# A change to a kernel

A Trainium2 kernel in raw Bass. Each change is traced through the code before it is run; then its result is given, and at the end why.

## The inputs

From the reference program:

~~~python
kernel_name = 'mk_macaron_d1_jaxref_r8_0da64a'
_drawn_inputs = setup_inputs
def setup_inputs(seed: int=0):
    np.random.seed(seed)
    _w = jnp.asarray
    def _L0_attn_setup():
        import jax, jax.numpy as jnp
        import numpy as np
        BATCH, SEQ, D_EMBED, N_HEADS, D_HEAD = (1, 256, 128, 16, 64)
        MASK_VAL = 10000000000.0
        key = jax.random.key(seed)
        ks = jax.random.split(key, 5)
        s = 1.0 / np.sqrt(D_EMBED).astype(np.float32)
        return {'x': jax.random.normal(ks[0], (BATCH, SEQ, D_EMBED), jnp.float32), 'W_Q': jax.random.normal(ks[1], (N_HEADS, D_HEAD, D_EMBED), jnp.float32) * s, 'W_K': jax.random.normal(ks[2], (N_HEADS, D_HEAD, D_EMBED), jnp.float32) * s, 'W_V': jax.random.normal(ks[3], (N_HEADS, D_HEAD, D_EMBED), jnp.float32) * s, 'W_O': jax.random.normal(ks[4], (N_HEADS, D_EMBED, D_HEAD), jnp.float32) * s}
    _L0_attn_in = _L0_attn_setup()
    def _L0_ffn_setup():
        import jax, jax.numpy as jnp
        import numpy as np
        NEG_INF = jnp.float32(-1000000000.0)
        def _router(x, Wr, br, top_k=2):
            logits = jnp.einsum('bsd,de->bse', x, Wr) + br
            _, top_idx = jax.lax.top_k(logits, top_k)
            num_experts = logits.shape[-1]
            mask = jnp.any(top_idx[..., None] == jnp.arange(num_experts), axis=-2)
            sparse_logits = jnp.where(mask, logits, NEG_INF)
            weights = jax.nn.softmax(sparse_logits, axis=-1)
            return (weights, top_idx, mask)
        key = jax.random.key(seed)
        ks = jax.random.split(key, 8)
        B, S, D, E, H = (4, 256, 128, 8, 512)
        sd = 1.0 / np.sqrt(D)
        sh = 1.0 / np.sqrt(H)
        x = jax.random.normal(ks[0], (B, S, D), dtype=jnp.float32)
        Wr = jax.random.normal(ks[1], (D, E), dtype=jnp.float32) * sd
        br = jnp.zeros((E,), dtype=jnp.float32)
        W1 = jax.random.normal(ks[2], (E, D, H), dtype=jnp.float32) * sd
        b1 = jnp.zeros((E, H), dtype=jnp.float32)
        W2 = jax.random.normal(ks[3], (E, H, D), dtype=jnp.float32) * sh
        b2 = jnp.zeros((E, D), dtype=jnp.float32)
        return {'x': x, 'Wr': Wr, 'br': br, 'W1': W1, 'b1': b1, 'W2': W2, 'b2': b2}
    _L0_ffn_in = _L0_ffn_setup()
    _d = {'L0_attn_x': _L0_attn_in['x'], 'L0_attn_W_Q': _L0_attn_in['W_Q'], 'L0_attn_W_K': _L0_attn_in['W_K'], 'L0_attn_W_V': _L0_attn_in['W_V'], 'L0_attn_W_O': _L0_attn_in['W_O'], 'L0_ffn_Wr': _L0_ffn_in['Wr'], 'L0_ffn_br': _L0_ffn_in['br'], 'L0_ffn_W1': _L0_ffn_in['W1'], 'L0_ffn_b1': _L0_ffn_in['b1'], 'L0_ffn_W2': _L0_ffn_in['W2'], 'L0_ffn_b2': _L0_ffn_in['b2']}
    _x0 = _d['L0_attn_x']
    _d['L0_attn_x'] = jax.random.normal(jax.random.fold_in(jax.random.key(seed), 1), (8, 512, 128), dtype=_x0.dtype)
    del _x0
    return _d
def setup_inputs(seed=0):
    import zlib
    import numpy as np
    out = dict(_drawn_inputs(seed))
    spreads = {'L0_ffn_br': (0.0, 0.1), 'L0_ffn_b1': (0.0, 0.1), 'L0_ffn_b2': (0.0, 0.1)}
    factors = {}
    for name, (base, spread) in spreads.items():
        noise = np.random.default_rng([zlib.crc32(name.encode()), seed]).standard_normal(out[name].shape)
        drawn = base * np.exp(spread * noise) if base else spread * noise
        out[name] = jnp.asarray(drawn.astype(out[name].dtype))
    for name, factor in factors.items():
        out[name] = (out[name] * factor).astype(out[name].dtype)
    return out
~~~

## The kernel

This version passes the check below. Parts that the changes do not touch are left out, as marked.

~~~python
import concourse.bass as bass
from concourse import mybir
from contextlib import ExitStack
def macaron_block_kernel(
    nc: bass.Bass,
    x: bass.AP,
    w_q: bass.AP,
    w_k: bass.AP,
    w_v: bass.AP,
    w_o: bass.AP,
    w_r: bass.AP,
    b_r: bass.AP,
# ... lines 13 to 17 left out
):
# ... lines 19 to 25 left out
    P = 128
    BATCH, SEQ, D = x.shape
    HEADS, DH, _ = w_q.shape
    TOKENS = BATCH * SEQ
    TILES = TOKENS // P
    QT = SEQ // P
    PAIRS = HEADS // 2
    STEPS = BATCH * PAIRS
    EXPERTS, _, HIDDEN = w_1.shape
    CHUNKS = HIDDEN // P
    TOP = 2
# ... lines 37 to 39 left out
    R = 2
    TS = R * P
    ROW = D + 16
    TOK, BEST, GATE1, STEP = range(D, D + 4)
    EARLY = 8
    NTS = [0, (TOP * TOKENS + EXPERTS * (TS - 1)) // TS]
# ... lines 46 to 49 left out
    SEEN = range(3, 7)
    ORDERED = whole_by(SEEN[-1])
    UNITS_LEFT = (TOP * TOKENS - EARLY * P + EXPERTS * (P - 1)) // P
# ... lines 53 to 59 stand in the diff
    RESULTS = [sum(P if h else TS for h in HALVES[:n]) for n in range(NTS[0] + 1)]
    assert TOP * 2 * SEQ - EXPERTS * (P - 1) > (EARLY - 1) * P and whole_by(SEEN[0]) > 0
    LANDED = {0: 2, EARLY: SEEN[0], **{EARLY + whole_by(b - 1): b for b in SEEN[1:]}, EARLY + ORDERED: BATCH}
    def half(f, n):
        return f == 0 and HALVES[n] == 1
    def halved(c):
# ... lines 66 to 71 stand in the diff
    U1 = 3
    TABLES = [[(0, EARLY, range(0, 2)), (EARLY, EARLY + ORDERED, range(2, SEEN[-1])), (EARLY + ORDERED, NTS[0], range(SEEN[-1], BATCH))],
              [(0, full_tiles(6), range(0, 6)), (full_tiles(6), full_tiles(7), range(6, 7)), (full_tiles(7), NTS[1], range(7, BATCH))]]
    TURNS = [(EARLY + 1, TABLES[0][2][0]), ()]
    FIRST_DONE = TABLES[0][2][0] + 2 * FIRST_NEEDED
# ... lines 77 to 87 stand in the diff
    with ctx:
        def sb(name, shape, dt=fp32):
            return ctx.enter_context(nc.sbuf_tensor(name, shape, dt))
        def sem(name):
            return ctx.enter_context(nc.semaphore(name))
        ident = sb("ident", [P, P])
        causal = sb("causal", [P, SEQ])
        before_bf = sb("before_bf", [P, P], bf16)
        ones_bf = sb("ones_bf", [P, P], bf16)
# ... lines 97 to 100 left out
        w2_sb = sb("w2_sb", [P, EXPERTS * CHUNKS * D])
        b1_t = sb("b1_t", [P, EXPERTS * CHUNKS])
# ... lines 103 to 110 stand in the diff
        class Lots:
            def __init__(self, name, columns):
# ... lines 113 to 118 left out
        xs = sb("xs", [P, TILES, D])
        lot = Lots("arena", 11776)
        xr0 = lot(TILES * ROW).rearrange("p (t d) -> p t d", t=TILES)
        b2g = [[lot(R * D).rearrange("p (r d) -> p r d", r=R) for i in range(4)]]
        lot.used = 0
        b2g.append([lot(R * D).rearrange("p (r d) -> p r d", r=R) for i in range(4)])
        lot.used = 0
# ... lines 126 to 136 left out
        lot = Lots("arena2", 4 * PAIRS * D + P)
# ... lines 138 to 140 left out
        lot.used = 0
        inv_bc = [lot(SEQ).rearrange("p (q t) -> p q t", t=QT) for i in range(2)]
# ... lines 143 to 148 stand in the diff
        neg_max = [sb(f"neg_max{i}", [P, 2, QT]) for i in range(2)]
# ... lines 150 to 153 left out
        mean = sb("mean", [P, TILES])
        half_var = sb("half_var", [P, TILES])
        rstd = sb("rstd", [P, TILES])
# ... lines 157 to 172 left out
        SPARE = EXPERTS * REGION
# ... lines 174 to 180 left out
        own = sb("own", [P, EXPERTS])
# ... lines 182 to 190 left out
        left = sb("left", [P, 1])
        grouped = sb("grouped", [P, 2, len(SEEN)])
        ranks = sb("ranks", [P, 2, len(SEEN)])
        group_bf = sb("group_bf", [P, len(SEEN)], bf16)
# ... lines 195 to 197 left out
        taken_bf = sb("taken_bf", [P, EXPERTS], bf16)
        own_taken = sb("own_taken", [P, EXPERTS])
        rank = sb("rank", [P, 1])
        kinds_bf = sb("kinds_bf", [P, 4], bf16)
        kinds = sb("kinds", [P, 4])
# ... lines 203 to 208 left out
        LAST = NTS[0] - EARLY - ORDERED
# ... lines 210 to 215 left out
        there_bf = sb("there_bf", [P, 1], bf16)
        chosen = sb("chosen", [P, 1])
# ... lines 218 to 239 left out
        w1_hi, w1_lo = ([a[0][:, :] for a in pair] for pair in ((q_hi, k_hi), (q_lo, k_lo)))
# ... lines 241 to 246 left out
        x_slots = [nc.dram_tensor(f"x_slots{f}", [SPARE + TS, ROW], fp32).ap() for f in range(2)]
# ... lines 248 to 251 left out
        psum = ctx.enter_context(nc.psum_tensor("psum", [P, 8, 512], fp32))
        bank = [psum[:, i, :] for i in range(8)]
# ... lines 254 to 263 left out
        wt_ps, wt_hi_ready, wt_lo_ready = sem("wt_ps"), sem("wt_hi_ready"), sem("wt_lo_ready")
        bias_ps, bias_ready = sem("bias_ps"), sem("bias_ready")
        chain = sem("chain")
        norm_ready = sem("norm_ready")
# ... lines 268 to 278 left out
        x_lane = [sem(f"x_lane{i}") for i in range(UNDERWAY)]
# ... lines 280 to 297 stand in the diff
        row_taken = sem("row_taken")
        w1_hi_ready = sem("w1_hi_ready")
        w1_lo_ready = sem("w1_lo_ready")
        up_ps = sem("up_ps")
# ... lines 302 to 304 left out
        y_put = [sem(f"y_put{i}") for i in range(YRING)]
        y_stored = [sem(f"y_stored{i}") for i in range(YRING)]
        found = sem("found")
# ... lines 308 to 313 stand in the diff
        xa_ready = sem("xa_ready")
# ... lines 315 to 336 left out
        def wait(engine, semaphore, value):
            if value > 0:
                engine.wait_ge(semaphore, value)
# ... lines 340 to 351 left out
        def tables(f, t):
            return f * len(TABLES[0]) + t + 1
# ... lines 354 to 367 left out
        SCATTERED = 16 * TOP * QT
# ... lines 369 to 373 left out
        XT_BANK, AUX = bank[2], bank[3]
        WT_BANKS = [bank[0], bank[1], bank[2]]
        LOGIT_BANKS = [bank[5], bank[2], bank[5]]
        H_BANKS = [(bank[0], bank[1]), (bank[4], bank[5])]
        Y_BANKS = [bank[6], bank[7]]
        RANKS0, FACTS0 = AUX[:, 0:64], AUX[:, 64:64 + 2 * LAST]
        TAKEN = bank[4][:, 256:256 + EXPERTS]
# ... lines 381 to 403 left out
        def _(sp):
            def blank_rows(f, row):
                rows = x_slots[f][bass.ds(row, TS), :].rearrange("(p r) d -> p (r d)", r=R)
# ... lines 407 to 419 left out
            def blank_ends(f, first, experts):
                _, values = nc.values_load_multi_w_load_instructions(
                    end_i[f][0:1, first:first + experts], engines=[mybir.EngineType.SP], min_val=0, max_val=SPARE - TS,
                    skip_runtime_bounds_check_because="an expert's rows end a tile before its region's end at the latest")
                for row in values:
                    blank_rows(f, row).then_inc(blanked[f], 16)
            known = {}
            def know(f, n):
                if starts_table(f, n):
                    sp.wait_ge(tabled, tables(f, table_of(f, n)))
                known[f, n] = number_of(mybir.EngineType.SP, row_i[f], n, SPARE), expert(mybir.EngineType.SP, f, n)
            def load_tile(f, n):
                c = FIRST[f] + n
# ... lines 433 to 447 stand in the diff
                        if f == 1:
                            blank_ends(1, 0, EXPERTS)
                        sp.wait_ge(blanked[f], 16 * (EXPERTS + 1))
                    if f == 1:
                        for b in TABLES[f][t][2]:
                            sp.wait_ge(x_put[b], SCATTERED)
                if f == 0 and n in LANDED:
# ... lines 455 to 465 stand in the diff
                sp.wait_ge(y_ready, n + 1)
                r = 1 if half(0, n) else R
                sp.dma_start(y_tiles[RESULTS[n]:RESULTS[n + 1], :].rearrange("(p r) d -> p r d", r=r), y_sb[n % YRING][:, 0:r, :]).then_inc(y_stored[n % YRING], 16)
            def spread_sums(i):
                par = i % 2
                sp.wait_ge(inv_ready, i + 1)
                sp.dma_start(inv_dram[par].rearrange("h q t -> q h t"), inv_sum[par][:, :, :]).then_inc(inv_stored, 16)
                sp.wait_ge(inv_stored, 16 * (i + 1))
# ... lines 474 to 482 left out
            for n in range(NTS[0] - BEHIND, NTS[0]):
# ... lines 484 to 490 stand in the diff
                    for j in range(YRING):
# ... lines 492 to 498 stand in the diff
            for b in range(NTS[1] - FETCH_AT, BATCH):
                fetch_results(b)
            sp.wait_ge(out_stored, 16 * BATCH)
        @block.gpsimd
        def _(pool):
            pool.memset(ident[:, :], 0.0).then_inc(ident_zero, 1)
# ... lines 505 to 556 left out
            def put(u, k, t, done):
                f = UNITS[u][0]
                at_tile = unit_tiles(u).start + t
                pool.indirect_dma_start(
# ... lines 561 to 567 stand in the diff
                pool.tensor_tensor(batch, batch, xc[b % 2], ALU.add).then_inc(joined, 1)
            def all_stored(tiles):
                for j in range(YRING):
                    pool.wait_ge(y_stored[j], stored(last_in_place(j, tiles)))
            def fetch(b, t, k, tiles):
# ... lines 573 to 579 stand in the diff
                    pool.indirect_dma_start(
                        out=y_rows[:, :], out_offset=bass.IndirectOffsetOnAxis(ap=y_tok[n % YRING][:, r:r + 1], axis=0),
                        in_=y_sb[n % YRING][:, r, :], in_offset=None).then_inc(y_put[n % YRING], 16)
            for u in range(U1):
                pool.wait_ge(routed, u + 1)
                for t in range(unit_tiles(u).stop - unit_tiles(u).start):
                    if t % QT == 0:
                        pool.wait_ge(xr_ready, UNITS[u][1][t // QT] + 1)
                    for k in range(TOP):
                        number_put = TOP * (unit_tiles(u).start + t) + k
                        wait(pool, x_lane[number_put % UNDERWAY], 16 * (number_put // UNDERWAY))
# ... lines 591 to 597 left out
            for i in range(STEPS):
# ... lines 599 to 601 left out
                    join(1)
# ... lines 603 to 609 stand in the diff
                if s == JOIN_STEP and b + 2 < BATCH:
# ... lines 611 to 617 left out
            for j in range(TOP * QT):
                if j == 2:
                    pool.wait_ge(z_ps, STEPS - 1)
# ... lines 621 to 633 left out
        def _(act):
# ... lines 635 to 637 left out
            def normalise(g):
                for t in range(g * QT, (g + 1) * QT):
                    ins = act.activation(xr0[:, t, 0:D], xs[:, t, :], ACT.Identity, bias=shift[:, t:t + 1], scale=rstd[:, t:t + 1])
                ins.then_inc(xr_ready, 1)
# ... lines 642 to 645 left out
            def take_gates(u):
                act.wait_ge(delta_ready, u + 1)
                width = unit_tiles(u).stop - unit_tiles(u).start
                act.activation(e_delta[:, 0:width], delta[:, 0:width], ACT.Exp).then_inc(exp_delta, 1)
            def take_weights(n):
                act.wait_ge(wt_ps, n + 1)
                cols = slice(n % 2 * 512, (n % 2 + 1) * 512)
                dst = (wq_hi, wk_hi, wv_hi, wo_t)[n // 2]
                act.activation(dst[:, cols], WT_BANKS[n % 3], ACT.Copy, scale=SCALE if n < 2 else 1.0).then_inc(wt_hi_ready, 1)
            def prepare_bias():
                act.wait_ge(bias_ps, 1)
                act.activation(b1_t[:, :], bank[5][:, 0:EXPERTS * CHUNKS], ACT.Copy).then_inc(bias_ready, 1)
            def take_for_attention(b, source):
                act.wait_ge(xat_ps, b + 1)
                act.activation(xn_hi[b % 2][:, :], source, ACT.Copy).then_inc(xn_hi_ready, 1)
            def high_w(f, n):
# ... lines 662 to 670 stand in the diff
                wait(act, up_ps, 2 * (c - 1))
                if half(f, n):
                    act.activation(xh[side(f, n)][:, :], XT_BANK[:, 0:P], ACT.Copy).then_inc(xg_hi_ready, 1)
                else:
                    act.activation(xg_hi[side(f, n)][:, :], XT_BANK[:, 0:TS], ACT.Copy).then_inc(xg_hi_ready, 1)
            def relu(f, n):
                c = FIRST[f] + n
                rows = P if half(f, n) else TS
                if starts_table(f, n):
                    act.wait_ge(tabled, tables(f, table_of(f, n)))
# ... lines 681 to 762 left out
            def normalise_unit(u):
                act.wait_ge(norm_ready, u + 1)
                for g in UNITS[u][1]:
                    normalise(g)
            def turned_rows(g):
                take_rows(g, bank[6 + g % 2])
# ... lines 769 to 793 stand in the diff
            experts(1)
            for b in range(BATCH):
                act.wait_ge(combined, b + 1)
                act.dma_start(batch_rows(out_rows, b), xs[:, b * QT:(b + 1) * QT, :]).then_inc(out_stored, 16)
        @block.vector
        def _(dve):
            chained = [0]
            def mark(ins):
                chained[0] += 1
                ins.then_inc(chain, 1)
                return chained[0]
            def after(step):
                dve.wait_ge(chain, step)
            def link(ins):
                after(mark(ins))
# ... lines 809 to 812 left out
            def finish(work):
                for _ in work:
                    pass
            def chain_of(first, then):
                yield from first
                yield from then
            def measure(tokens, col):
                for n in range(tokens.shape[1]):
                    ins = dve.bn_stats(bn[:, col + n, :], tokens[:, n, :])
                    if n + 1 == tokens.shape[1]:
                        step = mark(ins)
                    yield
                after(step)
            def moments(tiles):
# ... lines 827 to 864 left out
            def normalise(tokens, dst, col, ready):
                for n in range(tokens.shape[1]):
                    ins = dve.tensor_scalar(dst[:, n, 0:D], tokens[:, n, :], mean[:, col + n:col + n + 1],
                                            rstd[:, col + n:col + n + 1], ALU.subtract, ALU.mult)
                    if n % QT == QT - 1:
                        ins.then_inc(ready, 1)
                    yield
# ... lines 872 to 877 left out
            def take_logits(u, source):
                w = width(u)
                tiles = unit_tiles(u)
# ... lines 881 to 889 left out
            def choose(u):
                w = width(u)
                rows = rows_of(u)
# ... lines 893 to 917 left out
            def weigh(u):
                w = width(u)
                rows = rows_of(u)
                dve.wait_ge(exp_delta, u + 1)
                step = mark(dve.tensor_scalar(gate0[:, 0:w], e_delta[:, 0:w], 1.0, 2.0, ALU.add, ALU.mult))
                yield
                after(step)
                step = mark(dve.reciprocal(gate0[:, 0:w], gate0[:, 0:w]))
                yield
                after(step)
                step = mark(dve.tensor_tensor(rows[:, :, GATE1], gate0[:, 0:w], e_delta[:, 0:w], ALU.mult))
                yield
                after(step)
                step = mark(dve.tensor_tensor(rows[:, :, STEP], gate0[:, 0:w], rows[:, :, GATE1], ALU.subtract))
                yield
                after(step)
            def place_rows(u, source):
                f, batches = UNITS[u]
                w = width(u)
                rows = rows_of(u)
# ... lines 938 to 1050 left out
            def early_halves():
# ... lines 1052 to 1055 left out
                yield
                after(step)
# ... lines 1058 to 1071 stand in the diff
                step = mark(dve.scalar_tensor_tensor(out=chosen[:, :], in0=rank[:, :], scalar=float(EARLY), in1=there[:, :],
                                                     op0=ALU.is_lt, op1=ALU.mult))
                for i in range(2):
                    ins = dve.tensor_scalar(hits0[:, 0, i, 0:EARLY], tile_no[:, 0:EARLY], rank[:, 0:1], first_facts[:, 0, i:i + 1],
                                            ALU.is_equal, ALU.mult)
# ... lines 1077 to 1086 stand in the diff
                step = mark(dve.tensor_reduce(own_end[:, :], own_taken[:, :], AX.X, ALU.add))
# ... lines 1088 to 1097 left out
            def whole_tiles():
# ... lines 1099 to 1110 left out
                after(step)
                dve.tensor_copy(grouped[:, 1, :], unseen[:, 1:])
# ... lines 1113 to 1122 stand in the diff
                step = mark(dve.tensor_reduce(rank[:, :], ranks[:, :, :].rearrange("p k g -> p (k g)"), AX.X, ALU.add))
                yield
# ... lines 1125 to 1133 left out
            def last_tiles():
# ... lines 1135 to 1145 left out
                after(step)
# ... lines 1147 to 1160 stand in the diff
                after(step)
                dve.tensor_reduce(fulls[:, :], RANKS0[:, 36:38], AX.X, ALU.add)
# ... lines 1163 to 1195 left out
            def find_results(b):
                tiles = slice(b * QT, (b + 1) * QT)
# ... lines 1198 to 1232 left out
            def low_w(f, n):
                if half(f, n):
# ... lines 1235 to 1241 stand in the diff
                    return
                c = FIRST[f] + n
                dve.wait_ge(xg_hi_ready, c + 1)
                dve.tensor_tensor(xg_lo[side(f, n)][:, :], XT_BANK[:, 0:TS], xg_hi[side(f, n)][:, :].bitcast(fp32),
                                  ALU.subtract).then_inc(xg_lo_ready, 1)
            def take_row(f, n, work=()):
                c = FIRST[f] + n
                tall = 1 if half(f, n) else R
# ... lines 1250 to 1256 stand in the diff
                    dve.wait_ge(y_stored[n % YRING], stored(n - YRING))
                if f == 1 and n < YRING:
# ... lines 1259 to 1265 stand in the diff
                step = mark(dve.scalar_tensor_tensor(out=share[:, 0:tall], in0=row[:, :, BEST], scalar=key_n[f][:, n:n + 1],
                                                     in1=row[:, :, STEP], op0=ALU.is_equal, op1=ALU.mult))
# ... lines 1268 to 1270 left out
                if f == 0:
                    ins.then_inc(row_taken, 1)
                    dve.wait_ge(row_taken, c + 1)
# ... lines 1274 to 1297 left out
            def split_for_attention(b):
                dve.wait_ge(xn_hi_ready, b + 1)
                dve.tensor_tensor(xn_lo[b % 2][:, :], RING_A, xn_hi[b % 2][:, :].bitcast(fp32),
                                  ALU.subtract).then_inc(xn_lo_ready, 1)
            def experts(f):
# ... lines 1303 to 1305 left out
                else:
# ... lines 1307 to 1315 stand in the diff
                        take_y(f, n - 2, among)
# ... lines 1317 to 1362 left out
                    if f == 1 and n == COMBINE_AT:
                        work = chain_of(combine(0), combine(1))
                    if turning:
# ... lines 1366 to 1372 stand in the diff
                        go_on(work)
                    elif pace > 1:
# ... lines 1375 to 1414 left out
            def batch_of(b):
                return xs[:, b * QT:(b + 1) * QT, :]
# ... lines 1417 to 1433 left out
            def last_unit():
                b = BATCH - 1
                yield from measure(batch_of(b), 0)
                yield from moments(slice(0, QT))
# ... lines 1438 to 1444 stand in the diff
                    yield from measure(batch_of(b - 1), QT)
                yield from moments(slice(0 if b + 1 < BATCH else QT, 2 * QT if b > 0 else QT))
                if b + 1 < BATCH:
                    yield from normalise(batch_of(b + 1), xa[(b + 1) % 2], 0, xa_ready)
# ... lines 1449 to 1463 stand in the diff
                work = iter(())
                for i in range(STEPS):
# ... lines 1466 to 1528 left out
            def unit_moments(first, last):
                cols = slice(unit_tiles(first).start, unit_tiles(last).stop)
                yield from moments(cols)
                dve.scalar_tensor_tensor(out=shift[:, cols], in0=mean[:, cols], scalar=-1.0, in1=rstd[:, cols],
                                         op0=ALU.mult, op1=ALU.mult).then_inc(norm_ready, 1)
                yield
            def unit_measures(u):
                dve.wait_ge(x_loaded[u], 16)
                yield from measure(xs[:, unit_tiles(u), :], unit_tiles(u).start)
# ... lines 1538 to 1552 left out
            def side_by_side(*works):
                works = list(works)
                while works:
                    works = [work for work in works if next(work, works) is not works]
            def place_unit(u):
                yield from choose(u)
                yield from weigh(u)
                yield from place_rows(u, bank[4])
            def split_all():
                for n in range(6):
                    split_weights(n)
                    yield
# ... lines 1565 to 1571 left out
            finish(unit_moments(0, 0))
            dve.wait_ge(const_ready, 2)
# ... lines 1574 to 1586 stand in the diff
            attention()
# ... lines 1588 to 1591 left out
        def _(pe):
# ... lines 1593 to 1604 left out
            def turn_tokens(g):
                pe.wait_ge(x_loaded[first_unit(g)], 16)
                wait(pe, xt_taken, g - 1)
                transpose_rows(g, xs[:, g * QT:(g + 1) * QT, :], bank[6 + g % 2])
            def first_logits(g):
                logits(g, LOGIT_BANKS[first_unit(g)], g * QT * EXPERTS, wr_centred)
# ... lines 1611 to 1626 left out
            def order_tiles(t, dst):
                pe.wait_ge(there_ready, t + 1)
                pe.matmul(dst[:, 0:1], later_bf[:, :], ones_bf[:, 0:1], start=True, stop=True).then_inc(order_ps, 1)
            def list_tiles(t, dst):
# ... lines 1631 to 1650 stand in the diff
                pe.wait_ge(hits0_ready, t + 1)
# ... lines 1652 to 1656 left out
            def prepare_bias():
                rows = EXPERTS * CHUNKS
                pe.transpose(bank[5][:, 0:rows], b1_nat, ident[0:rows, 0:rows]).then_inc(bias_ps, 1)
            def prepare_weights(n):
                pe.wait_ge(w_loaded, 64)
                wait(pe, wt_hi_ready, n - 2)
                wait(pe, wt_lo_ready, min(n - 2, 6))
                for a in range(4):
                    j = 4 * (n % 2) + a
                    rows = (wq_nat, wk_nat, wv_nat)[n // 2][:, j, :] if n < 6 else wo_nat[:, 2 * j:2 * j + 2, :].rearrange("e a h -> e (a h)")
                    ins = pe.transpose(WT_BANKS[n % 3][:, a * P:(a + 1) * P], rows, ident[:, :])
                ins.then_inc(wt_ps, 1)
            def split_matmul(dst, hi, lo, moving_hi, moving_lo):
                pe.matmul(dst, lo, moving_hi, start=True, stop=False)
                pe.matmul(dst, hi, moving_lo, start=False, stop=False)
# ... lines 1672 to 1692 stand in the diff
            def up(f, n):
# ... lines 1694 to 1697 left out
                pe.wait_ge(xg_lo_ready, splits(c + 1))
                pe.wait_ge(w1_lo_ready, splits(c + 1))
                wait(pe, h_ready, 2 * (c - 1))
# ... lines 1701 to 1783 left out
            def project_v(c, ring):
# ... lines 1785 to 1788 left out
                rows = slice(c % QT * P, (c % QT + 1) * P)
# ... lines 1790 to 1915 left out
            def place_unit(u):
                wait(pe, places_taken, u)
                count(u, bank[4])
# ... lines 1919 to 1922 left out
            turn_tokens(1)
            pe.wait_ge(centred, 1)
# ... lines 1925 to 1950 stand in the diff
            pe.wait_ge(places_taken, U1)
# ... lines 1952 to 1978 left out
~~~

## The check

Each version is built for the chip and then run in the instruction-level simulator with its race detector on. The run must end, and the outputs must be finite and agree with the reference within bounds. A version can fail by a data race, a semaphore race, a deadlock, NaN or inf, wrong values, a read of memory that it has not written, or a refusal by the build. The simulator fills memory that was never written with NaN and refuses most reads of bytes that still belong to an earlier tile.

## Change 1, to the kernel above

~~~diff
--- before.py
+++ after.py
@@ -53,7 +53,7 @@
     LATE_HALVES = EXPERTS + 1 if (UNITS_LEFT - EXPERTS) % 2 else EXPERTS
     LAST_FULL = (UNITS_LEFT - LATE_HALVES) // 2 - ORDERED
     FIRST_NEEDED = EXPERTS - 1
-    LAST_KINDS = [1] * FIRST_NEEDED + [0] * FIRST_NEEDED + [1] * (LATE_HALVES - FIRST_NEEDED) + [0] * (LAST_FULL - FIRST_NEEDED)
+    LAST_KINDS = [0] * FIRST_NEEDED + [1] * FIRST_NEEDED + [1] * (LATE_HALVES - FIRST_NEEDED) + [0] * (LAST_FULL - FIRST_NEEDED)
     HALVES = [1] * EARLY + [0] * ORDERED + LAST_KINDS
     NTS[0] = len(HALVES)
     FIRST = [0, NTS[0]]
@@ -66,6 +66,12 @@
         return c < NTS[0] and HALVES[c] == 1
     def side(f, n):
         return (n + (1 - f) * (NTS[0] - 1)) % 2
+    def ring_slot(c):
+        return c % RING[0] if c < NTS[0] else (c - NTS[0]) % RING[1]
+    def last_user(c):
+        return max([b for b in range(c) if ring_slot(b) == ring_slot(c)], default=None)
+    def landed(c):
+        return 16 * sum(ring_slot(b) == ring_slot(c) for b in range(c + 1))
     def splits(c):
         return sum(not half(0, n) for n in range(min(c, NTS[0]))) + max(0, c - NTS[0])
     UNITS = [(0, range(0, 2)), (0, range(2, 5)), (0, range(5, BATCH)), *((1, range(b, b + 1)) for b in range(BATCH))]
@@ -77,11 +83,11 @@
     assert SEQ == 2 * TS and FIRST_DONE < NTS[0]
     def done_after(b):
         return max(TABLES[1][-1][0] + EXPERTS, (TOP * (b + 1) * SEQ + EXPERTS * (TS - 1)) // TS)
-    XRING, WRING, YRING = 3, 3, 16
+    RING, YRING = [5, 3], 16
     BEHIND = 5
     UNDERWAY = 8
-    BLANK_AT = 9
-    WHOLE_AT, LAST_AT, NORM_AT = 1, 9, NTS[0] - 2
+    BLANK_AT = EARLY + 4
+    WHOLE_AT, LAST_AT, NORM_AT = 1, 9, NTS[0] - 5
     FETCH_AT, COMBINE_AT = 34, 35
     LAST_PUT_AT = 9
     ctx = ExitStack()
@@ -103,8 +109,8 @@
         b2_bc = sb("b2_bc", [P, EXPERTS, D])
         wr_sb = sb("wr_sb", [D, EXPERTS])
         br_bc = sb("br_bc", [P, EXPERTS])
-        xg = [sb(f"xg{i}", [P, R * ROW]) for i in range(XRING)]
-        w1_raw = [sb(f"w1_raw{i}", [D, HIDDEN]) for i in range(WRING)]
+        xg = [sb(f"xg{i}", [P, R * ROW])[:, :] for i in range(RING[1])]
+        w1_raw = [sb(f"w1_raw{i}", [D, HIDDEN])[:, :] for i in range(RING[1])]
         xr1 = [sb(f"xr1_{i}", [P, QT, ROW])[:, :, :] for i in range(2)]
         xh = [sb(f"xh{i}", [D, P]) for i in range(2)]
         y_sb = [sb(f"y_sb{i}", [P, R, D]) for i in range(YRING)]
@@ -143,6 +149,9 @@
         z_sb = lot(SEQ)
         xa = [lot(SEQ).rearrange("p (t d) -> p t d", t=QT) for i in range(2)]
         xc = [lot(SEQ).rearrange("p (t d) -> p t d", t=QT) for i in range(2)]
+        assert HIDDEN == SEQ
+        w1_raw += [inv_bc[i].rearrange("p q t -> p (q t)") for i in range(2)]
+        xg += [lot(R * ROW) for i in range(2)]
         xn_hi = [sb(f"xn_hi{i}", [D, SEQ], fp32r) for i in range(2)]
         xn_lo = [sb(f"xn_lo{i}", [D, SEQ], fp32r) for i in range(2)]
         q_hi, q_lo, k_hi, k_lo = ([sb(f"{n}{i}", [P, SEQ], fp32r) for i in range(2)] for n in ("q_hi", "q_lo", "k_hi", "k_lo"))
@@ -280,18 +289,16 @@
         x_put = [sem(f"x_put{b}") for b in range(BATCH)]
         key_ready, keys_ps = sem("key_ready"), sem("keys_ps")
         there_ready = sem("there_ready")
-        early_ready, early_ps = sem("early_ready"), sem("early_ps")
-        chosen_ready, taken_ps = sem("chosen_ready"), sem("taken_ps")
-        groups_ready, groups_ps = sem("groups_ready"), sem("groups_ps")
-        kinds_ready, kinds_ps = sem("kinds_ready"), sem("kinds_ps")
+        ranked_ready, ranked_ps = sem("ranked_ready"), sem("ranked_ps")
+        EARLY_THERE, EARLY_CHOSEN, GROUPS, KINDS = range(1, 5)
         hits0_ready, facts0_ps = sem("hits0_ready"), sem("facts0_ps")
         order_ps = sem("order_ps")
         hits_ready = sem("hits_ready")
         facts_ps = sem("facts_ps")
         tabled = sem("tabled")
         blanked = [sem(f"blanked{f}") for f in range(2)]
-        xg_loaded = [sem(f"xg_loaded{i}") for i in range(XRING)]
-        w1_loaded = [sem(f"w1_loaded{i}") for i in range(WRING)]
+        xg_loaded = [sem(f"xg_loaded{i}") for i in range(RING[0])]
+        w1_loaded = [sem(f"w1_loaded{i}") for i in range(RING[0])]
         xgt_ps = sem("xgt_ps")
         xg_hi_ready = sem("xg_hi_ready")
         xg_lo_ready = sem("xg_lo_ready")
@@ -308,6 +315,7 @@
         ye_loaded = [sem(f"ye_loaded{b}") for b in range(BATCH)]
         combined = sem("combined")
         out_stored = sem("out_stored")
+        first_loaded = [sem(f"first_loaded{h}") for h in range(2)]
         ya_loaded = [sem(f"ya_loaded{i}") for i in range(2)]
         first_added = sem("first_added")
         joined = sem("joined")
@@ -433,15 +441,17 @@
                 if (f, n) not in known:
                     know(f, n)
                 row, e = known[f, n]
-                if f == 0 and 0 <= n - BLANK_AT < 4:
-                    if n == BLANK_AT:
-                        sp.wait_ge(tabled, tables(0, 1))
-                    blank_ends(0, 2 * (n - BLANK_AT), 2)
-                if c >= WRING and halved(c - WRING):
-                    sp.wait_ge(up_ps, 2 * (c - WRING + 1))
-                elif c >= WRING:
-                    sp.wait_ge(w1_lo_ready, splits(c - WRING + 1))
-                sp.dma_start(w1_raw[c % WRING][:, :], w_1[bass.ds(e, 1), :, :].rearrange("o d n -> (o d) n")).then_inc(w1_loaded[c % WRING], 16)
+                if f == 0 and 0 <= n - BLANK_AT < EXPERTS:
+                    blank_ends(0, n - BLANK_AT, 1)
+                b = last_user(c)
+                if b is None and c >= RING[1]:
+                    sp.wait_ge(wt_ps, 8)
+                    sp.wait_ge(bias_ps, 1)
+                elif b is not None and halved(b):
+                    sp.wait_ge(up_ps, 2 * (b + 1))
+                elif b is not None:
+                    sp.wait_ge(w1_lo_ready, splits(b + 1))
+                sp.dma_start(w1_raw[ring_slot(c)], w_1[bass.ds(e, 1), :, :].rearrange("o d n -> (o d) n")).then_inc(w1_loaded[ring_slot(c)], 16)
                 if starts_table(f, n):
                     t = table_of(f, n)
                     if t == len(TABLES[f]) - 1:
@@ -455,11 +465,12 @@
                     puts = TOP * QT * LANDED[n]
                     for j in range(UNDERWAY):
                         sp.wait_ge(x_lane[j], 16 * len(range(j, puts, UNDERWAY)))
-                wait(sp, row_taken, c - XRING + 1)
+                if b is not None:
+                    sp.wait_ge(row_taken, b + 1)
                 if half(f, n):
-                    sp.dma_start(xg[c % XRING][:, 0:ROW], x_slots[f][bass.ds(row, P), :]).then_inc(xg_loaded[c % XRING], 16)
+                    sp.dma_start(xg[ring_slot(c)][:, 0:ROW], x_slots[f][bass.ds(row, P), :]).then_inc(xg_loaded[ring_slot(c)], 16)
                 else:
-                    sp.dma_start(xg[c % XRING][:, :], x_slots[f][bass.ds(row, TS), :].rearrange("(p r) d -> p (r d)", r=R)).then_inc(xg_loaded[c % XRING], 16)
+                    sp.dma_start(xg[ring_slot(c)], x_slots[f][bass.ds(row, TS), :].rearrange("(p r) d -> p (r d)", r=R)).then_inc(xg_loaded[ring_slot(c)], 16)
                 if n + 1 < NTS[f] and not starts_table(f, n + 1):
                     know(f, n + 1)
             def store_tile(n):
@@ -484,7 +495,7 @@
                 store_tile(n)
             for i in range(STEPS):
                 spread_sums(i)
-                if STEPS - 4 <= i < STEPS - 4 + XRING:
+                if STEPS - 4 <= i < STEPS - 4 + RING[1]:
                     load_tile(1, i - (STEPS - 4))
             def fetch_results(b):
                 if b == 0 or done_after(b) > done_after(b - 1):
@@ -492,7 +503,7 @@
                         sp.wait_ge(y_put[j], R * stored(last_in_place(j, done_after(b))))
                 for k in range(TOP):
                     sp.dma_start(ye[b][k], batch_rows(y_rows, k * BATCH + b)).then_inc(ye_loaded[b], 16)
-            for n in range(XRING, NTS[1]):
+            for n in range(RING[1], NTS[1]):
                 load_tile(1, n)
                 if n >= FETCH_AT:
                     fetch_results(n - FETCH_AT)
@@ -561,7 +572,7 @@
                     out=x_slots[f][:, :], out_offset=bass.IndirectOffsetOnAxis(ap=slot[f][:, k, at_tile:at_tile + 1], axis=0),
                     in_=rows_of(u)[:, t, :], in_offset=None).then_inc(done, 16)
             def join(b):
-                pool.wait_ge(ya_loaded[b % 2], SCATTERED * (b // 2 + 1))
+                pool.wait_ge(ya_loaded[b % 2], SCATTERED * ((b + 1) // 2))
                 batch = xs[:, b * QT:(b + 1) * QT, :]
                 pool.tensor_tensor(batch, batch, xa[b % 2], ALU.add).then_inc(first_added, 1)
                 pool.wait_ge(first_added, b)
@@ -573,7 +584,7 @@
                 pool.indirect_dma_start(
                     out=(xa, xc)[k][b % 2][:, t, :], out_offset=None, in_=y_tiles[0:RESULTS[tiles], :],
                     in_offset=bass.IndirectOffsetOnAxis(ap=y_at[:, k, b * QT + t:b * QT + t + 1], axis=0),
-                ).then_inc(ya_loaded[b % 2], 16)
+                ).then_inc(ya_loaded[b % 2] if b > 0 else first_loaded[t * 2 // QT], 16)
             def put_results(n):
                 pool.wait_ge(y_ready, FIRST[1] + n + 1)
                 for r in range(R):
@@ -603,7 +614,7 @@
                 if s < QT and b + 2 < BATCH:
                     if s == 0:
                         pool.wait_ge(xat_ps, b + 1)
-                        wait(pool, joined, b + 1)
+                        wait(pool, joined, b)
                         pool.wait_ge(found, b + 3)
                     for k in range(TOP):
                         fetch(b + 2, s, k, NTS[0])
@@ -662,9 +673,9 @@
                 if half(f, n):
                     return
                 c = FIRST[f] + n
-                act.wait_ge(w1_loaded[c % WRING], 16 * (c // WRING + 1))
+                act.wait_ge(w1_loaded[ring_slot(c)], landed(c))
                 wait(act, up_ps, 2 * (c - 1))
-                act.activation(w1_hi[side(f, n)][:, :], w1_raw[c % WRING][:, :], ACT.Copy).then_inc(w1_hi_ready, 1)
+                act.activation(w1_hi[side(f, n)][:, :], w1_raw[ring_slot(c)], ACT.Copy).then_inc(w1_hi_ready, 1)
             def high_x(f, n):
                 c = FIRST[f] + n
                 act.wait_ge(xgt_ps, c + 1)
@@ -769,25 +780,19 @@
             turned_rows(0)
             turned_rows(1)
             normalise_unit(0)
-            turned_rows(2)
             take_gates(0)
-            for g in range(3, 5):
+            for g in range(2, 7):
                 turned_rows(g)
-            act.wait_ge(norm_ready, 2)
-            normalise(2)
-            turned_rows(5)
             take_gates(1)
-            normalise(3)
-            normalise(4)
-            turned_rows(6)
             turned_rows(7)
-            for n in range(8):
+            for n in range(3):
                 take_weights(n)
-            act.wait_ge(norm_ready, 3)
-            for g in UNITS[2][1]:
-                normalise(g)
+            normalise_unit(1)
+            take_gates(2)
+            for n in range(3, 8):
+                take_weights(n)
+            normalise_unit(2)
             prepare_bias()
-            take_gates(2)
             high_x(0, 0)
             experts(0)
             attention()
@@ -1058,14 +1063,14 @@
                 step = mark(dve.tensor_tensor(left[:, :], ends[:, 2:3], starts[:, :], ALU.subtract))
                 yield
                 after(step)
-                dve.tensor_scalar(there_bf[:, :], left[:, :], float(P), None, ALU.is_ge).then_inc(early_ready, 1)
+                dve.tensor_scalar(there_bf[:, :], left[:, :], float(P), None, ALU.is_ge).then_inc(ranked_ready, 1)
                 step = mark(dve.tensor_scalar(there[:, :], left[:, :], float(P), None, ALU.is_ge))
                 yield
                 after(step)
                 step = mark(dve.tensor_scalar(first_facts[:, 0, :], place_facts[:, :], there[:, 0:1], None, ALU.mult))
                 yield
                 after(step)
-                dve.wait_ge(early_ps, 1)
+                dve.wait_ge(ranked_ps, EARLY_THERE)
                 step = mark(dve.tensor_copy(rank[:, :], RANKS0[:, 0:1]))
                 yield
                 after(step)
@@ -1077,10 +1082,10 @@
                 ins.then_inc(hits0_ready, 1)
                 yield
                 after(step)
-                dve.tensor_scalar(taken_bf[:, :], own[:, :], chosen[:, 0:1], None, ALU.mult).then_inc(chosen_ready, 1)
+                dve.tensor_scalar(taken_bf[:, :], own[:, :], chosen[:, 0:1], None, ALU.mult).then_inc(ranked_ready, 1)
                 yield
                 yield from write_first(0)
-                dve.wait_ge(taken_ps, 1)
+                dve.wait_ge(ranked_ps, EARLY_CHOSEN)
                 step = mark(dve.tensor_tensor(own_taken[:, :], own[:, :], TAKEN, ALU.mult))
                 yield
                 after(step)
@@ -1113,10 +1118,10 @@
                 step = mark(dve.tensor_tensor(grouped[:, 0, :], unseen[:, 0:len(SEEN)], unseen[:, 1:], ALU.subtract))
                 yield
                 after(step)
-                dve.tensor_copy(group_bf[:, :], grouped[:, 0, :]).then_inc(groups_ready, 1)
+                dve.tensor_copy(group_bf[:, :], grouped[:, 0, :]).then_inc(ranked_ready, 1)
                 yield
             def whole_ranks():
-                dve.wait_ge(groups_ps, 1)
+                dve.wait_ge(ranked_ps, GROUPS)
                 step = mark(dve.tensor_tensor(ranks[:, :, :], grouped[:, :, :], RANKS0[:, 16:16 + 2 * len(SEEN)].rearrange("p (k g) -> p k g", k=2), ALU.mult))
                 yield
                 after(step)
@@ -1147,14 +1152,14 @@
                 step = mark(dve.tensor_tensor(kinds[:, 3:4], is_odd[:, :], kinds[:, 2:3], ALU.subtract))
                 yield
                 after(step)
-                dve.tensor_copy(kinds_bf[:, :], kinds[:, :]).then_inc(kinds_ready, 1)
+                dve.tensor_copy(kinds_bf[:, :], kinds[:, :]).then_inc(ranked_ready, 1)
                 yield
                 for i, (facts_of, where) in enumerate(((place_facts, is_full), (place_facts, any_left), (second, is_full))):
                     step = mark(dve.tensor_scalar(first_facts[:, i, :], facts_of[:, :], where[:, 0:1], None, ALU.mult))
                 yield
                 after(step)
             def last_ranks():
-                dve.wait_ge(kinds_ps, 1)
+                dve.wait_ge(ranked_ps, KINDS)
                 counted_ahead, counted_all = (RANKS0[:, 32 + 4 * i:36 + 4 * i].rearrange("p (k o) -> p k o", o=2) for i in range(2))
                 step = mark(dve.tensor_copy(behind_needed[:, :], counted_all[:, :, 0]))
                 yield
@@ -1235,7 +1240,7 @@
                     return
                 c = FIRST[f] + n
                 dve.wait_ge(w1_hi_ready, splits(c + 1))
-                dve.tensor_tensor(w1_lo[side(f, n)][:, :], w1_raw[c % WRING][:, :], w1_hi[side(f, n)][:, :].bitcast(fp32),
+                dve.tensor_tensor(w1_lo[side(f, n)][:, :], w1_raw[ring_slot(c)], w1_hi[side(f, n)][:, :].bitcast(fp32),
                                   ALU.subtract).then_inc(w1_lo_ready, 1)
             def low_x(f, n):
                 if half(f, n):
@@ -1250,7 +1255,7 @@
                 if starts_table(f, n):
                     dve.wait_ge(tabled, tables(f, table_of(f, n)))
                 e = expert(mybir.EngineType.DVE, f, n)
-                row = xg[c % XRING][:, 0:tall * ROW].rearrange("p (r d) -> p r d", r=tall)
+                row = xg[ring_slot(c)][:, 0:tall * ROW].rearrange("p (r d) -> p r d", r=tall)
                 if half(f, n):
                     dve.wait_ge(xgt_ps, c + 1)
                 if f == 0 and n >= YRING:
@@ -1259,7 +1264,7 @@
                     dve.wait_ge(y_stored[n % YRING], stored(last_in_place(n % YRING, NTS[0])))
                 if f == 1 and n >= YRING:
                     dve.wait_ge(y_put[n % YRING], R * stored(n - YRING))
-                dve.wait_ge(xg_loaded[c % XRING], 16 * (c // XRING + 1))
+                dve.wait_ge(xg_loaded[ring_slot(c)], landed(c))
                 if f == 1:
                     dve.scalar_tensor_tensor(out=late[:, :], in0=slot_no[:, :], scalar=rem[:, n:n + 1], in1=behind[:, n, :],
                                              op0=ALU.is_ge, op1=ALU.mult)
@@ -1307,9 +1312,9 @@
                     work = last_unit()
                 for n in range(f, NTS[f]):
                     turning = n + 1 in TURNS[f]
-                    pace = 3 if f == 0 and (n <= WHOLE_AT or n >= NORM_AT) else 1
+                    pace = 3 if f == 0 and n <= WHOLE_AT else 1
                     combining = f == 1 and n >= COMBINE_AT
-                    among = work if f == 1 and not combining else ()
+                    among = work if f == 1 and not combining or f == 0 and n > NORM_AT else ()
                     if not combining:
                         go_on(work, pace)
                     if n >= 2 and n not in TURNS[f]:
@@ -1366,7 +1371,7 @@
                         low_w(f, n + 1)
                     if n + 1 < NTS[f]:
                         low_x(f, n + 1)
-                        among = work if f == 1 and not combining else ()
+                        among = work if f == 1 and not combining or f == 0 and n >= NORM_AT else ()
                         go_on(among)
                         take_row(f, n + 1, among)
                     if combining:
@@ -1438,7 +1443,7 @@
                 yield from second_rows(b, 0)
             def next_measures(b):
                 if b + 1 < BATCH:
-                    dve.wait_ge(joined, b + 2)
+                    dve.wait_ge(joined, b + 1)
                     yield from measure(batch_of(b + 1), 0)
             def norms(b):
                 if b > 0:
@@ -1449,15 +1454,23 @@
                 if b > 0:
                     yield from second_rows(b - 1, QT)
             def first_norm():
-                dve.wait_ge(ya_loaded[0], SCATTERED)
-                link(dve.tensor_tensor(batch_of(0), batch_of(0), xa[0], ALU.add))
-                yield
-                dve.tensor_tensor(batch_of(0), batch_of(0), xc[0], ALU.add).then_inc(joined, 1)
-                dve.wait_ge(joined, 1)
-                yield
-                yield from measure(batch_of(0), 0)
-                yield from moments(slice(0, QT))
-                yield from normalise(batch_of(0), xa[0], 0, xa_ready)
+                for h in range(2):
+                    tiles = slice(h * QT // 2, (h + 1) * QT // 2)
+                    rows = xs[:, tiles, :]
+                    dve.wait_ge(first_loaded[h], SCATTERED // 2)
+                    step = mark(dve.tensor_tensor(rows, rows, xa[0][:, tiles, :], ALU.add))
+                    yield
+                    after(step)
+                    step = mark(dve.tensor_tensor(rows, rows, xc[0][:, tiles, :], ALU.add))
+                    yield
+                    after(step)
+                    yield from measure(rows, tiles.start)
+                    yield from moments(tiles)
+                    for t in range(tiles.start, tiles.stop):
+                        ins = dve.tensor_scalar(xa[0][:, t, :], xs[:, t, :], mean[:, t:t + 1], rstd[:, t:t + 1], ALU.subtract, ALU.mult)
+                        if t == QT - 1:
+                            ins.then_inc(xa_ready, 1)
+                        yield
             def attention():
                 split_k(0)
                 split_q(0)
@@ -1574,13 +1587,12 @@
             dve.wait_ge(router_w_loaded, 32)
             take_logits(0, LOGIT_BANKS[0])
             finish(place_unit(0))
-            side_by_side(early_halves(), unit_measures(1))
-            side_by_side(unit_moments(1, 1), unit_measures(2))
+            side_by_side(early_halves(), chain_of(unit_measures(1), unit_moments(1, 1)))
             take_logits(1, LOGIT_BANKS[1])
-            finish(place_unit(1))
-            side_by_side(unit_moments(2, 2), split_all())
+            side_by_side(place_unit(1), chain_of(unit_measures(2), unit_moments(2, 2)))
             take_logits(2, LOGIT_BANKS[2])
-            finish(place_unit(2))
+            finish(choose(2))
+            side_by_side(chain_of(weigh(2), place_rows(2, bank[4])), split_all())
             dve.wait_ge(const_ready, 3)
             dve.wait_ge(w2_loaded, 32)
             experts(0)
@@ -1631,20 +1643,20 @@
                 pe.wait_ge(hits_ready, t + 1)
                 pe.matmul(dst[:, 8:8 + 3 * NTS[1]], ones[:, :], hits[:, :, :].rearrange("p i n -> p (i n)"), start=True, stop=True).then_inc(facts_ps, 1)
             def order_early():
-                pe.wait_ge(early_ready, 1)
-                pe.matmul(RANKS0[:, 0:1], before_bf[:, :], there_bf[:, :], start=True, stop=True).then_inc(early_ps, 1)
+                pe.wait_ge(ranked_ready, EARLY_THERE)
+                pe.matmul(RANKS0[:, 0:1], before_bf[:, :], there_bf[:, :], start=True, stop=True).then_inc(ranked_ps, 1)
             def count_early():
-                pe.wait_ge(chosen_ready, 1)
-                pe.matmul(TAKEN, ones_bf[:, :], taken_bf[:, :], start=True, stop=True).then_inc(taken_ps, 1)
+                pe.wait_ge(ranked_ready, EARLY_CHOSEN)
+                pe.matmul(TAKEN, ones_bf[:, :], taken_bf[:, :], start=True, stop=True).then_inc(ranked_ps, 1)
             def order_whole():
-                pe.wait_ge(groups_ready, 1)
+                pe.wait_ge(ranked_ready, GROUPS)
                 g = len(SEEN)
                 pe.matmul(RANKS0[:, 16:16 + g], before_bf[:, :], group_bf[:, :], start=True, stop=True)
-                pe.matmul(RANKS0[:, 16 + g:16 + 2 * g], ones_bf[:, :], group_bf[:, :], start=True, stop=True).then_inc(groups_ps, 1)
+                pe.matmul(RANKS0[:, 16 + g:16 + 2 * g], ones_bf[:, :], group_bf[:, :], start=True, stop=True).then_inc(ranked_ps, 1)
             def order_last():
-                pe.wait_ge(kinds_ready, 1)
+                pe.wait_ge(ranked_ready, KINDS)
                 pe.matmul(RANKS0[:, 32:36], before_bf[:, :], kinds_bf[:, :], start=True, stop=True)
-                pe.matmul(RANKS0[:, 36:40], ones_bf[:, :], kinds_bf[:, :], start=True, stop=True).then_inc(kinds_ps, 1)
+                pe.matmul(RANKS0[:, 36:40], ones_bf[:, :], kinds_bf[:, :], start=True, stop=True).then_inc(ranked_ps, 1)
             def list_first(t):
                 n0, n1, _ = TABLES[0][t]
                 w = n1 - n0
@@ -1672,21 +1684,21 @@
                 return pe.matmul(dst, hi, moving_hi, start=False, stop=True)
             def transpose_x(f, n):
                 c = FIRST[f] + n
-                pe.wait_ge(xg_loaded[c % XRING], 16 * (c // XRING + 1))
+                pe.wait_ge(xg_loaded[ring_slot(c)], landed(c))
                 if c > 0 and halved(c - 1):
                     pe.wait_ge(xg_hi_ready, c)
                 elif c > 0:
                     pe.wait_ge(xg_lo_ready, splits(c))
                 for r in range(1 if half(f, n) else R):
-                    ins = pe.transpose(XT_BANK[:, r * P:(r + 1) * P], xg[c % XRING][:, r * ROW:r * ROW + D], ident[:, :])
+                    ins = pe.transpose(XT_BANK[:, r * P:(r + 1) * P], xg[ring_slot(c)][:, r * ROW:r * ROW + D], ident[:, :])
                 ins.then_inc(xgt_ps, 1)
             def up_half(f, n):
                 c = FIRST[f] + n
                 pe.wait_ge(xg_hi_ready, c + 1)
-                pe.wait_ge(w1_loaded[c % WRING], 16 * (c // WRING + 1))
+                pe.wait_ge(w1_loaded[ring_slot(c)], landed(c))
                 wait(pe, h_ready, 2 * (c - 1))
                 for k in range(CHUNKS):
-                    ins = pe.matmul(H_BANKS[side(f, n)][k // 2][:, k % 2 * P:(k % 2 + 1) * P], w1_raw[c % WRING][:, k * P:(k + 1) * P], xh[side(f, n)][:, :],
+                    ins = pe.matmul(H_BANKS[side(f, n)][k // 2][:, k % 2 * P:(k % 2 + 1) * P], w1_raw[ring_slot(c)][:, k * P:(k + 1) * P], xh[side(f, n)][:, :],
                                     start=True, stop=True)
                     if k % 2 == 1:
                         ins.then_inc(up_ps, 1)
@@ -1925,26 +1937,28 @@
             first_logits(0)
             first_logits(1)
             turn_tokens(2)
+            turn_tokens(3)
             pe.wait_ge(const_ready, 2)
             place_unit(0)
-            turn_tokens(3)
-            order_early()
             first_logits(2)
             turn_tokens(4)
+            order_early()
+            first_logits(3)
+            turn_tokens(5)
             list_first(0)
             count_early()
-            first_logits(3)
             first_logits(4)
-            turn_tokens(5)
+            first_logits(5)
             turn_tokens(6)
+            first_logits(6)
+            turn_tokens(7)
+            first_logits(7)
             place_unit(1)
-            first_logits(5)
-            turn_tokens(7)
-            first_logits(6)
-            first_logits(7)
-            for n in range(8):
+            for n in range(3):
                 prepare_weights(n)
             place_unit(2)
+            for n in range(3, 8):
+                prepare_weights(n)
             pe.wait_ge(logits_taken, U1)
             pe.wait_ge(router_w_loaded, 32)
             prepare_bias()
~~~

### Trace

1. Hunks in order.
   - `LAST_KINDS` reordered: seven full tiles first, then halves.
   - `ring_slot`, `last_user`, `landed` added.
   - `RING = [5, 3]`; `BLANK_AT`, `NORM_AT` move.
   - `xg`, `w1_raw` gain two slots each in `arena2`.
   - Eight ranking semaphores become `ranked_ready`/`ranked_ps`.
   - `first_loaded` added; `ya_loaded` and `joined` counts shift.
   - SP load waits and blank schedule change; three preloads stay for f=1.
   - ACT, DVE and PE ring indices change.
   - `among`/`pace` change; `first_norm` works in halves.
   - Prologue orders change on ACT, DVE and PE (banks 0-7).

2. Sizes. TOKENS=4096, QT=4, STEPS=64, UNITS_LEFT=(7168+1016)//128=63, LATE_HALVES=9, LAST_FULL=27-ORDERED. So NTS[0]=8+ORDERED+9+27-ORDERED=44. The body of `whole_by` is left out. The guaranteed number of whole tiles after batch b is (1024b-1024-8*255+255)//256, which gives 1 at b=3, as the assertion needs, and 13 at b=6. With ORDERED=13 the last table starts at 21 and holds 7 full, 9 half and 7 full tiles.

3. Does the new kind order disturb a turn? `TURNS` is (9, 21). Tile 21 is now full after full tile 20, the same kinds as 8 to 9. Full to half occurs at 28 and half to full at 37, and both transitions existed before. Positions 21..34 hold the same set of needed tiles, so FIRST_DONE=35 keeps its meaning. The code that matches a rank to a position in the last table is left out. `HALVES` and `RESULTS` follow the list.

4. Blanking. The removed wait was for `tabled` at 2. `load_tile(0, 8)` calls `know`, because the previous trip refuses to look over a table start, and it waits for `tables(0,1)`=2. Tiles 12..19 blank experts 0..7. The final table waits for `16 * (EXPERTS + 1)` at tile 21, after all eight have been issued, so the wait can be met.

5. Ring arithmetic. c=0,1,2 have no earlier user. c=3,4 have none and take the `wt_ps` 8 and `bias_ps` 1 waits. c=5 has b=0, a half: `up_ps` 2 and `row_taken` 1. c=43 has b=38. c=44 is slot 0 with b=40; c=45 has 41; c=46 has 42; c=47 has 44. `landed(5)`=32, and `landed(44)` is 16*(9+1)=160, since slot 0 had nine loads (0,5,...,40). Increments and waits agree.

6. Space in `arena2`: 4*8*128+128=4224 columns. `inv_bc` takes 1024, `z_sb` 512, `xa` 1024, `xc` 1024, which is 3584. Two more `xg` of 288 reach 4160. It fits. The earlier tenants are the natural weights and bias, read by PE transposes. `wt_ps` 8 and `bias_ps` 1 cover those reads before `w1_raw[3]` or `xg[3]` is written, and SP issues both DMAs after the wait.

7. Do the borrowed `inv_bc` slots collide with attention? SP writes `inv_bc` in `spread_sums`, after `store_tile(43)` has waited for `y_ready` 44. Tile 43 is full and sits in slot 3. Its output needs `up`, which needs `w1_lo_ready`, so ACT and DVE have read the raw weights. f=1 uses slots 0..2 only. The reuse is ordered.

8. Merged semaphores. DVE increments `ranked_ready` for there, chosen, groups, kinds, in that order; PE increments `ranked_ps` in the same order. Before each later increment DVE has waited for the preceding `ranked_ps`. Each semaphore has one incrementing engine, and values 1..4 keep their meaning.

9. PE prologue. `turn_tokens(3)` waits for `xt_taken` 2, which ACT's `turned_rows(0)` and `(1)` supply. Could `first_logits(5)` overwrite bank 5 under `take_logits(0)`? It comes after `place_unit(0)`, whose count needs picks made after unit 0's logits were taken. `prepare_weights(2)` reuses bank 2, the bank of unit 1's logits; `place_unit(1)` precedes it and needs unit 1's choice. Bank 4's `TAKEN` is read before unit 1 is chosen on DVE.

10. Is there a cycle in the prologue? ACT takes groups 2..6, then gates 1, then group 7. PE's `turn_tokens(6)` needs group 4 taken only, and group 7's transpose does not wait for gates 1. DVE's `choose(1)` needs logits 2..4 only, so `take_gates(1)` proceeds. PE prepares weights 0,1,2 without positive waits, ACT takes them, and `take_gates(2)` follows with `choose(2)` finished.

11. The new interleave of `weigh(2)` and `place_rows(2)` with `split_all`: `weigh` yields four times, so `split_weights(3)` runs before `place_rows` starts. It needs ACT's fourth weight, hence PE's `prepare_weights(3)`, after `place_unit(2)`. If PE's count waited for something issued inside `place_rows`, this would hang. The count's wait and the picks' increment are left out. `finish(choose(2))` runs completely first, so picks published there suffice. No printed line makes a cycle.

12. Moments now run beside `early_halves` and `place_unit(1)`. Printed outputs `mean`, `rstd` and `shift` are distinct from placement tensors. `delta` is safe: `weigh(1)` has waited for `exp_delta` 2 before `choose(2)` writes. The internals of `moments` are left out.

13. First join. `fetch` of batch 0 sends t=0,1 to `first_loaded[0]` and t=2,3 to `[1]`: 2 tiles*2 results*16=64=`SCATTERED // 2`. `ya_loaded[0]` then counts batches 2,4,6 as 1,2,3, matching `(b + 1) // 2`; `ya_loaded[1]` counts 1,3 as 1,2. `joined` comes only from Pool, reaching b at batch b, so `next_measures` waiting for b+1 fits.

14. Fetching batch 2 into `xa[0]` and `xc[0]` skips the `joined` wait at b=0. `xat_ps` 1 follows `xa_ready`, which DVE gives after both chained adds of half 1, and half 0's steps are waited before that. So the reads of `xc[0]` and `xa[0]` are complete. Each add waits for its `chain` step before measurement. The Trainium skill's VectorE page says DRAIN alone does not make such a read safe; the explicit waits do.

15. NORM_AT=39. The fetch needs stores of tiles up to 34. SP issues `store_tile(34)` after `load_tile(39)`, and tile 39 is already taken by DVE. Its `y_ready` 35 is past as well. DVE waiting for `first_loaded` does not hold up that load. `among` merely advances the same generator.

16. The riskiest new access is `xg[3..4]`/`w1_raw[3..4]` over weight memory, closed by `sp.wait_ge(wt_ps, 8)` and `sp.wait_ge(bias_ps, 1)`. What stays open is the left-out rank mapping, the count's wait and the scratch of `moments`. No printed line leads to a fault, so the forecast is that it passes.

Verdict before the run: it passes the check (chance of passing: 80 in 100).

### Result

The version failed with a data race.

~~~text
RaceCondition: Single-core race (core 0)
WRITE(xg2) without proper synchronization with prior op READ(xg2) which is PE instruction #5557, but this WRITE is only synchronized with PE instructions through #5547. The current op is SDMA packets on HWDGE queue of SP (qSPDynamicHW) engines 0,1,2,3,4,5,6,7,8,9,10,11,12,13,14,15 (#378 on engine 0).
Prior Instruction I-22839 :  PE Matmult wait:S[xg_lo_ready]>=41 out=[dt.float32@psum_set+1024:[[4096, 128], [1, 128]]] in=[dt.float32@ident_set:[[128, 128], [1, 128]], dt.float32@xg2_set:[[288, 128], [1, 128]]] start_tensor_calc=True stop_tensor_calc=True is_transpose=True tile_size=(128, 128) tile_position=(0, 0) 
Current Instruction I-1706 :  SP DMACopy out=[dt.float32@xg2_set:[[288, 128], [1, 288]], R64[SP_bcreg0_lo:SP_bcreg0_hi]] in=[dt.float32@x_slots1_set:R[SP_tmp_1704][[288, 128], [1, 288]], R64[SP_bcreg0_lo:SP_bcreg0_hi]] queue=qSPDynamicHW mode=Copy oob_is_err=True cce_op=AluOpType.bypass single_packet=False ant_dge_precooked=True  update:S[xg_loaded2]+=16
~~~

## Trying a fix

The message reports an SP load from `x_slots1` into `xg2` over a PE transpose that waited for `xg_lo_ready` 41. With `splits(44)` = 27, that transpose belongs to c=58, n=14; the next slot-2 tile is c=61, n=17. The change sets `b = last_user(c)`, 58 here, for `wait_ge(row_taken, b + 1)`. On an f=1 tile that starts a table, `for b in TABLES[f][t][2]` rebinds `b` in between: n=17 likely starts the second table, whose range(6, 7) leaves 6, so SP waits for 7, not 59. The old wait used `c - XRING + 1`. The repair must keep the last user through the loop; renaming the loop variable does so for all three f=1 tables. `w1_raw` takes its wait before the loop, and no other printed use of `last_user` has this slip.

~~~diff
--- before.py
+++ after.py
@@ -460,6 +460,6 @@
                         sp.wait_ge(blanked[f], 16 * (EXPERTS + 1))
                     if f == 1:
-                        for b in TABLES[f][t][2]:
-                            sp.wait_ge(x_put[b], SCATTERED)
+                        for batch in TABLES[f][t][2]:
+                            sp.wait_ge(x_put[batch], SCATTERED)
                 if f == 0 and n in LANDED:
                     puts = TOP * QT * LANDED[n]
~~~

Tile n=17 now waits for `row_taken` 59. DVE takes that row after `low_x`, whose `xg_hi_ready` wait follows the transposes of c=58. The first and third table starts regain their waits too. DVE and PE need no later load to reach these counts, so no new cycle appears, and no storage changes. A second fault could still hide in the later expert tiles or in the values, whose rank mapping is left out. Chance of passing: 89 in 100.

The patched version passed the check.

The run confirms that the loop over `TABLES[f][t][2]` spoiled the `row_taken` wait. It does not show which table start `n=17` is, nor where an f=1 tile increments `row_taken`: both rest on left-out lines, the first marked likely. The patch cures the fault and gives up nothing of the change. The same rename mends all three f=1 table starts, none tested alone. The patched version was not run on a chip.

## Why change 1 failed

A Python loop variable outlives its loop, and `load_tile` is one scope: a wait built from a name uses the value the name holds when that line is executed, not the one it was first given. Before the change the `row_taken` wait was built from `c`, which no loop there assigns.

The `w1_lo_ready` wait could not stand in for it: `low_w` waits for weights, not for the transpose. The Trainium skill's architecture overview says that engines synchronise only through semaphores, so a chip could transpose overwritten rows too; this was not run.

The trace in hindsight. Step 5 went wrong. It computed `last_user` for c=44 to 47 and closed with "Increments and waits agree", assuming that `b` kept that value down to the `row_taken` wait. For c=44 the printed loop over `range(0, 6)` already leaves `b` at 5, so the wait is for 6 instead of 41. That start is shielded by the earlier `store_tile(43)`, which waits for the last first-layer output. The later table starts have no such shield. Reading `load_tile` from assignment to last use would have shown the rebinding.

Step 10 says that PE prepares weights 0, 1 and 2 "without positive waits", but `prepare_weights` begins with `pe.wait_ge(w_loaded, 64)`; no failure came from it. Step 16 said that no printed line leads to a fault, and it ranked the borrowed weight memory as the riskiest access, while the fault sat in an old `xg` slot.

To carry over. When a change stores a value in a local name and uses it in a later wait, check every line between for a loop or assignment that rebinds the name, and evaluate the wait on the trips where that branch runs.
